# Setup phase: bank assignment, staging buffers and engine order for the last four W blocks, interleaved with the first convolution

A Trainium2 kernel in raw Bass, reviewed for correctness before it was run.

## The reference

~~~python
import numpy as np
import jax
import jax.numpy as jnp
def _softmax(x, axis=-1):
    return jax.nn.softmax(x, axis=axis)
def _gelu(x):
    return jax.nn.gelu(x, approximate=True)
def _silu(x):
    return jax.nn.silu(x)
def _sigmoid(x):
    return jax.nn.sigmoid(x)
def _layernorm(x, axis=-1, eps=1e-05):
    m = jnp.mean(x, axis=axis, keepdims=True)
    v = jnp.var(x, axis=axis, keepdims=True)
    return (x - m) / jnp.sqrt(v + eps)
def _scatter_add(tgt, idx, src, axis=0):
    return tgt.at[idx].add(src)
def _segment_sum(src, seg, n):
    return jax.ops.segment_sum(src, seg, n)
kernel_name = 'mk_adaln_ffn_d1_seqx_r4_71960d'
def setup_inputs(seed: int=0):
    np.random.seed(seed)
    _w = jnp.asarray
    def _rec_inputs():
        import jax
        import jax.numpy as jnp
        _rk = jax.random.key(seed)
        x = -0.000125 + 0.9999 * jax.random.normal(jax.random.fold_in(_rk, 1), (64, 64, 1024), jnp.float32)
        _lenS = 64 - jax.random.randint(jax.random.fold_in(_rk, 7), (64,), 0, max(1, 64 // 4) + 1, jnp.int32)
        _lenS2 = 64 - jax.random.randint(jax.random.fold_in(_rk, 8), (64,), 0, max(1, 64 // 4) + 1, jnp.int32)
        cond_128 = 0.0061147 + 1.02565 * jax.random.normal(jax.random.fold_in(_rk, 11), (64, 128), jnp.float32)
        fside_S_0 = -0.022604 + 0.987366 * jax.random.normal(jax.random.fold_in(_rk, 12), (64,), jnp.float32)
        return (x, cond_128, fside_S_0)
    x, cond_128, fside_S_0 = _rec_inputs()
    def _L0_cond_setup():
        import jax, jax.numpy as jnp
        import numpy as np
        from jax import lax
        N, C_IN, L = (32, 64, 1024)
        C_OUT, K, GROUPS = (64, 9, 4)
        C_DIM, PAD, STRIDE = (128, 4, 1)
        key = jax.random.key(seed)
        k1, k2, k3, k4, k5 = jax.random.split(key, 5)
        x = jax.random.normal(k1, (N, C_IN, L), dtype=jnp.float32)
        c = jax.random.normal(k2, (N, C_DIM), dtype=jnp.float32)
        weight = jax.random.normal(k3, (C_OUT, C_IN // GROUPS, K), dtype=jnp.float32)
        c_weight = jax.random.normal(k4, (C_OUT, C_DIM), dtype=jnp.float32)
        bias = jax.random.normal(k5, (C_OUT,), dtype=jnp.float32)
        return {'x': x, 'c': c, 'weight': weight, 'c_weight': c_weight, 'bias': bias}
    _L0_cond_all = _L0_cond_setup()
    _L0_cond_in = {k: v for k, v in _L0_cond_all.items() if k in ('weight', 'c_weight')}
    del _L0_cond_all
    def _L0_ffn_setup():
        import jax, jax.numpy as jnp
        import numpy as np
        C_CLAMP = 0.5
        EPS = 1e-06
        key = jax.random.key(seed)
        ks = jax.random.split(key, 6)
        B_, S, D, O, R, E = (4, 512, 1024, 1024, 16, 8)
        x = jax.random.normal(ks[0], (B_, S, D), dtype=jnp.float32)
        W = jax.random.normal(ks[1], (O, D), dtype=jnp.float32) * (1.0 / np.sqrt(D))
        b = jax.random.normal(ks[2], (O,), dtype=jnp.float32) * 0.01
        A = jax.random.normal(ks[3], (E, D, R), dtype=jnp.float32) * (1.0 / np.sqrt(D))
        Bm = jax.random.normal(ks[4], (E, R, O), dtype=jnp.float32) * (1.0 / np.sqrt(R))
        p_scores = jax.random.uniform(ks[5], (E,), dtype=jnp.float32)
        return {'x': x, 'W': W, 'b': b, 'A': A, 'B': Bm, 'p_scores': p_scores}
    _L0_ffn_all = _L0_ffn_setup()
    _L0_ffn_in = {k: v for k, v in _L0_ffn_all.items() if k in ('W', 'b', 'A', 'B', 'p_scores')}
    del _L0_ffn_all
    return {'x': x, 'cond_128': cond_128, 'fside_S_0': fside_S_0, 'L0_cond_weight': _L0_cond_in['weight'], 'L0_cond_c_weight': _L0_cond_in['c_weight'], 'L0_ffn_W': _L0_ffn_in['W'], 'L0_ffn_b': _L0_ffn_in['b'], 'L0_ffn_A': _L0_ffn_in['A'], 'L0_ffn_B': _L0_ffn_in['B'], 'L0_ffn_p_scores': _L0_ffn_in['p_scores']}
def reference(x, cond_128, fside_S_0, L0_cond_weight, L0_cond_c_weight, L0_ffn_W, L0_ffn_b, L0_ffn_A, L0_ffn_B, L0_ffn_p_scores):
    import jax
    import jax.numpy as jnp
    def _L0_cond_ref(x, c, weight, c_weight, bias):
        import jax, jax.numpy as jnp
        import numpy as np
        from jax import lax
        N, C_IN, L = (32, 64, 1024)
        C_OUT, K, GROUPS = (64, 9, 4)
        C_DIM, PAD, STRIDE = (128, 4, 1)
        out = lax.conv_general_dilated(x, weight, window_strides=(STRIDE,), padding=[(PAD, PAD)], dimension_numbers=('NCH', 'OIH', 'NCH'), feature_group_count=GROUPS)
        ctx = jnp.einsum('nd,od->no', c, c_weight)
        out = out + ctx[:, :, None] + bias[None, :, None]
        return out
    def _L0_ffn_ref(x, W, b, A, B, p_scores):
        import jax, jax.numpy as jnp
        import numpy as np
        C_CLAMP = 0.5
        EPS = 1e-06
        z = jnp.einsum('bsd,od->bso', x, W) + b
        u = jnp.einsum('bsd,edr->ebsr', x, A)
        m = jnp.einsum('ebsr,ero,e->bso', u, B, p_scores)
        norm_z = jnp.linalg.norm(z, axis=-1, keepdims=True)
        norm_m = jnp.linalg.norm(m, axis=-1, keepdims=True)
        gamma = jnp.minimum(C_CLAMP * norm_z / (norm_m + EPS), 1.0)
        return z + gamma * m
    x = x + _L0_ffn_ref(_L0_cond_ref(x, cond_128, L0_cond_weight, L0_cond_c_weight, fside_S_0), L0_ffn_W, L0_ffn_b, L0_ffn_A, L0_ffn_B, L0_ffn_p_scores)
    return x
_drawn_inputs = setup_inputs
def setup_inputs(seed=0):
    import zlib
    import numpy as np
    out = dict(_drawn_inputs(seed))
    spreads = {}
    factors = {'L0_ffn_b': 64.0}
    for name, (base, spread) in spreads.items():
        noise = np.random.default_rng([zlib.crc32(name.encode()), seed]).standard_normal(out[name].shape)
        drawn = base * np.exp(spread * noise) if base else spread * noise
        out[name] = jnp.asarray(drawn.astype(out[name].dtype))
    for name, factor in factors.items():
        out[name] = (out[name] * factor).astype(out[name].dtype)
    return out
~~~

## The kernel before

This version passed the check below.

~~~python
from contextlib import ExitStack
import concourse.bass as bass
from concourse import mybir
F32 = mybir.dt.float32
F32R = mybir.dt.float32r
BF16 = mybir.dt.bfloat16
ALU = mybir.AluOpType
ACT = mybir.ActivationFunctionType
AX_X = mybir.AxisListType.X
P = 128
BANK = 512
C_CLAMP = 0.5
EPS = 1e-6
def build(nc, x, cond, bias, conv_w, cond_w, ffn_w, ffn_b, ffn_a, ffn_bm, p_scores, out):
    N, C, L = x.shape
    CO, CI, K = conv_w.shape
    G = C // CI
    OG = CO // G
    PAD = K // 2
    S = P // CI
    J = L // S
    D = cond.shape[1]
    O = ffn_w.shape[0]
    E, _, R = ffn_a.shape
    ER = E * R
    NB = 4
    W2 = NB * C // P
    NT = NB // W2
    STEPS = N // NB
    XP = L + PAD
    JE = J + 2
    OB = O // P
    H = O // BANK
    SLOTS = 2 * S + S - 1
    Q0 = S // 4
    JB = J // 32
    KT = JB * Q0
    assert KT == S and J == P and OG * S == P and ER == P and S == 2 * PAD and H == 2 and G == NB == 4
    x_tiles = x.rearrange("(t w n) c l -> (t w) (n c) l", w=W2, n=NT)
    out_tiles = out.rearrange("(t w n) c l -> (t w) (n c) l", w=W2, n=NT)
    with ExitStack() as ctx:
        def sb(name, shape, dt=F32):
            return ctx.enter_context(nc.sbuf_tensor(name, shape, dt))
        def sem(name):
            return ctx.enter_context(nc.semaphore(name))
        wt_hi, wt_lo = (sb(f"wt_{h}", [P, S, O], F32R) for h in ("hi", "lo"))
        a_hi, a_lo = (sb(f"a_{h}", [P, S, ER], F32R) for h in ("hi", "lo"))
        pb_hi, pb_lo = (sb(f"pb_{h}", [P, O], F32R) for h in ("hi", "lo"))
        toep_hi, toep_lo = (sb(f"toep_{h}", [P, G, 2, P], F32R) for h in ("hi", "lo"))
        row_add = sb("row_add", [P, G, N])
        b_rows = sb("b_rows", [P, O])
        x_in = sb("x_in", [P, W2, XP])
        x_keep = sb("x_keep", [P, 2, W2, L])
        xq = sb("xq", [P, W2 * L])
        xe = sb("xe", [P, W2 * L])
        xs_hi, xs_lo = (sb(f"xs_{h}", [P, NB, G, JE], F32R) for h in ("hi", "lo"))
        y = sb("y", [P, 2, NB, J])
        yt = sb("yt", [P, 2, NB, J])
        yT_hi, yT_lo = (sb(f"yT_{h}", [P, 2, KT, W2 * P], F32R) for h in ("hi", "lo"))
        u_hi, u_lo = (sb(f"u_{h}", [P, W2 * P], F32R) for h in ("hi", "lo"))
        zb = sb("zb", [P, W2, O])
        squares = sb("squares", [P, O // 2])
        ident = sb("ident", [P, P])
        half = sb("half", [P, 2])
        ssq = sb("ssq", [P, W2, 2])
        norms = sb("norms", [P, W2, 2])
        den = sb("den", [P, W2])
        rden = sb("rden", [P, W2])
        gamma = sb("gamma", [P, W2])
        conv_nat = xe[0:CO, 0:CI * K]
        w_pad = sb("w_pad", [CO, SLOTS, CI])
        cond_nat = xe[0:N, CI * K:CI * K + D]
        cond_w_nat = xe[0:CO, CI * K + D:CI * K + 2 * D]
        w_spare = sb("w_spare", [P, BANK])
        condT = sb("condT", [D, N + CO])
        bias_nat = sb("bias_nat", [1, CO])
        p_nat = sb("p_nat", [1, E])
        p_wide = sb("p_wide", [1, ER])
        ones = sb("ones", [1, N])
        p_col = sb("p_col", [P, 1])
        wide = yt[:, :, :, :].rearrange("p b n j -> p b (n j)").rearrange("p b (g q o) -> p b g q o", g=G, q=S)
        cw_wide, bias_wide = wide[:, 0, :, :, :], wide[0:1, 1, :, :, :]
        a_nat = y[:, :, :, :].rearrange("p c n j -> p (c n j)").rearrange("p (e q r) -> p e q r", e=E, q=S)
        b_nat = zb[:, 1, :]
        w_slots = [zb[:, 0, :], zb[:, 1, :], x_keep[:, 0, 0, :], x_keep[:, 0, 1, :],
                   x_keep[:, 1, 0, :], x_keep[:, 1, 1, :], b_rows[:, :]]
        w_sorted = [v.rearrange("p (k x) -> p k x", k=KT // 2)
                    for v in (w_spare[:, :], squares[:, :], yt[:, 0, :, :].rearrange("p n j -> p (n j)"),
                              yt[:, 1, :, :].rearrange("p n j -> p (n j)"))]
        z_ps = ctx.enter_context(nc.psum_tensor("z_ps", [P, H, BANK], F32))
        m_ps = ctx.enter_context(nc.psum_tensor("m_ps", [P, H, BANK], F32))
        conv_ps = [ctx.enter_context(nc.psum_tensor(f"conv_ps{i}", [P, BANK], F32)) for i in range(3)]
        side = ctx.enter_context(nc.psum_tensor("side", [P, BANK], F32))
        toep_ps, a_ps = conv_ps[0:2], [conv_ps[2], side]
        w_banks = [z_ps[:, 0, :], z_ps[:, 1, :], m_ps[:, 0, :], m_ps[:, 1, :]]
        small_loaded, b_rows_loaded = sem("small_loaded"), sem("b_rows_loaded")
        a_loaded, b_loaded = sem("a_loaded"), sem("b_loaded")
        w_loaded = [sem(f"w_loaded{i}") for i in range(OB)]
        ident_zero, ident_ready, w_pad_zero, w_pad_ready = (
            sem(s) for s in ("ident_zero", "ident_ready", "w_pad_zero", "w_pad_ready"))
        consts_set = sem("consts_set")
        cond_turned, cond_copied, widened, toep_placed, rows_summed, rows_copied = (
            sem(s) for s in ("cond_turned", "cond_copied", "widened", "toep_placed", "rows_summed", "rows_copied"))
        toep_hi_ready, toep_ready = sem("toep_hi_ready"), sem("toep_ready")
        pool_sorted, act_sorted = sem("pool_sorted"), sem("act_sorted")
        w_turned, w_hi_ready, w_ready, w_late_ready = (
            sem(s) for s in ("w_turned", "w_hi_ready", "w_ready", "w_late_ready"))
        a_permuted, a_hi_ready, a_ready, pb_scaled, pb_hi_ready, pb_ready = (
            sem(s) for s in ("a_permuted", "a_hi_ready", "a_ready", "pb_scaled", "pb_hi_ready", "pb_ready"))
        conv_done, u_done, z_done, m_done = sem("conv_done"), sem("u_done"), sem("z_done"), sem("m_done")
        x_edge_hi, x_hi_ready, y_hi_ready, u_hi_ready, squared = (
            sem(s) for s in ("x_edge_hi", "x_hi_ready", "y_hi_ready", "u_hi_ready", "squared"))
        x_ended, x_turned, x_back, x_edge_lo, x_cleared = (
            sem(s) for s in ("x_ended", "x_turned", "x_back", "x_edge_lo", "x_cleared"))
        x_kept, x_lo_ready, conv_biased, y_turned, y_lo_ready, u_lo_ready = (
            sem(s) for s in ("x_kept", "x_lo_ready", "conv_biased", "y_turned", "y_lo_ready", "u_lo_ready"))
        z_biased, gamma_steps, out_ready = sem("z_biased"), sem("gamma_steps"), sem("out_ready")
        z_free, m_free = sem("z_free"), sem("m_free")
        x_added, norms_ready = sem("x_added"), sem("norms_ready")
        exchanged = sem("exchanged")
        x_loaded = [sem(f"x_loaded{w}") for w in range(W2)]
        stored = [[sem(f"stored{s}{w}") for w in range(W2)] for s in range(2)]
        block = ctx.enter_context(nc.Block())
        def steps(engine, step):
            with engine.Fori(0, STEPS // 2 - 1) as pair:
                step(pair * 2 + 1, 1, pair + 1)
                step(pair * 2 + 2, 0, pair + 1)
            step(STEPS - 1, 1, STEPS // 2)
        def is_last(t):
            return isinstance(t, int) and t == STEPS - 1
        def lower(v):
            return v[0:P // 2]
        def x_half(g0):
            return xq[:, :].rearrange("p (a jb g0 jf) -> p a g0 jb jf", jb=JB, g0=2, jf=32)[:, :, g0, :, :]
        x_column0 = lower(xq[:, :].rearrange("p (a jb g0 jf) -> p a g0 jb jf", jb=JB, g0=2, jf=32)[:, :, :, 0, 0])
        def xs_parts(v, g0):
            return v[:, :, :, 0:J].rearrange("p n (gp g0) (jb jf) -> p (n gp) g0 jb jf", g0=2, jf=32)[:, :, g0, :, :]
        def xs_last(v):
            return lower(v[:, :, :, J].rearrange("p n (gp g0) -> p (n gp) g0", g0=2))
        def toep_part(c, q0):
            hi, lo = (v[:, :, c, :].rearrange("p g (qq q0 o) -> p g qq q0 o", qq=4, q0=Q0)[:, :, :, q0, :]
                      for v in (toep_hi, toep_lo))
            nat = toep_ps[c][:, :].rearrange("p (q0 qq g o) -> p q0 g qq o", q0=Q0, qq=4, g=G)
            return hi, lo, nat[:, q0, :, :, :]
        POOL_SORTS, ACT_SORTS = (1, 3, 5, 7, 9, 11, 13), (0, 2, 4, 6, 8, 10, 12, 14, 15)
        def sorted_by(k):
            for sorts, signal in ((POOL_SORTS, pool_sorted), (ACT_SORTS, act_sorted)):
                if k in sorts:
                    return signal, sorts.index(k) + 1
        W_LATE = 2 * OB - 4
        def w_bank(k):
            return w_banks[k % 4 if k < W_LATE else 2 + k % 2]
        def bank_left(k):
            return (w_ready if k < W_LATE else w_hi_ready), k + 1
        def w_whole(k):
            w, a = divmod(k - W_LATE, 2)
            return x_keep[:, 1, w, a * BANK:(a + 1) * BANK].rearrange("p (q o) -> p q o", q=4)
        def w_part(v, k):
            ob, h = divmod(k, 2)
            return v[:, 4 * h:4 * h + 4, ob * P:(ob + 1) * P]
        def sort_w(engine, copy, k):
            ob, h = divmod(k, 2)
            engine.wait_ge(w_loaded[ob], 16)
            if k in (2, 3):
                engine.wait_ge(rows_summed, 1)
            if k >= len(w_sorted):
                engine.wait_ge(w_turned, k - len(w_sorted) + 1)
            for a in range(2):
                jb = 2 * h + a
                part = w_slots[ob % len(w_slots)][:, jb * 32 * S:(jb + 1) * 32 * S].rearrange("p (jf q) -> p q jf", q=S)
                dst = w_sorted[k % len(w_sorted)][:, a * Q0:(a + 1) * Q0, :].rearrange(
                    "p k (qq jf) -> p (k qq) jf", qq=4)
                last = copy(dst, part)
            last.then_inc(sorted_by(k)[0], 1)
        def add_x(engine, f, par, w):
            engine.wait_ge(z_biased, 4 * f + 2 * w + 2)
            engine.tensor_tensor(x_keep[:, par, w, :], x_keep[:, par, w, :], zb[:, w, :],
                                 ALU.add).then_inc(x_added, 1)
        @block.sync
        def _(sp):
            def load_x(tile, w):
                sp.dma_start(x_in[:, w, PAD:XP],
                             x_tiles[bass.ds(tile, 1), :, :].rearrange("a p l -> (a p) l")
                             ).then_inc(x_loaded[w], 16)
            def snapped(value):
                return value if isinstance(value, int) else sp.snap(value)
            def load_w(ob):
                sp.dma_start(w_slots[ob % len(w_slots)], ffn_w[ob * P:(ob + 1) * P, :]).then_inc(w_loaded[ob], 16)
            for w in range(W2):
                sp.sem_inc(stored[1][w], 16)
            for w in range(W2):
                load_x(w, w)
            sp.dma_start(conv_nat, conv_w.rearrange("o i k -> o (i k)")).then_inc(small_loaded, 16)
            sp.dma_start(cond_nat, cond).then_inc(small_loaded, 16)
            sp.dma_start(cond_w_nat, cond_w).then_inc(small_loaded, 16)
            sp.dma_start(bias_nat[:, :], bias.rearrange("(a o) -> a o", a=1)).then_inc(small_loaded, 16)
            sp.dma_start(p_nat[:, :], p_scores.rearrange("(a e) -> a e", a=1)).then_inc(small_loaded, 16)
            for ob in range(len(w_slots)):
                load_w(ob)
                if ob == OB // 2 - 1:
                    sp.dma_start(a_nat, ffn_a.rearrange("e (j q) r -> j e q r", q=S)).then_inc(a_loaded, 16)
            def load_next(t, w):
                tile, turned, kept = (snapped(v) for v in (W2 * t + W2 + w, 4 * t + 2 * w + 2, W2 * t + w + 1))
                sp.wait_ge(x_turned, turned)
                sp.wait_ge(x_kept, kept)
                load_x(tile, w)
            def exchange(t):
                first = isinstance(t, int) and t == 0
                turned, free = (snapped(v) for v in (4 * t + 4, t))
                sp.wait_ge(x_turned, turned)
                if not first:
                    sp.wait_ge(x_back, free)
                for a in range(4):
                    for b in range(4):
                        src = xq[32 * a:32 * a + 32, :].rearrange("p (w b x) -> p w b x", w=W2, b=4)
                        dst = xe[32 * b:32 * b + 32, :].rearrange("p (w a x) -> p w a x", w=W2, a=4)
                        sp.dma_start(dst[:, :, a, :], src[:, :, b, :]).then_inc(exchanged, 16)
            sp.wait_ge(cond_turned, 1)
            sp.wait_ge(w_pad_ready, 1)
            exchange(0)
            sp.wait_ge(w_turned, 2)
            load_w(OB - 1)
            for w in range(W2):
                load_next(0, w)
            sp.wait_ge(w_turned, 4)
            sp.dma_start(b_nat, ffn_bm.rearrange("e r o -> (e r) o")).then_inc(b_loaded, 16)
            sp.wait_ge(w_turned, 14)
            sp.dma_start(b_rows[:, :], ffn_b.rearrange("(a o) -> a o", a=1).partition_broadcast(P)
                         ).then_inc(b_rows_loaded, 16)
            def store(f, par, w):
                tile, whole = (snapped(v) for v in (W2 * f + w, W2 * f + w + 1))
                sp.wait_ge(out_ready, whole)
                sp.dma_start(out_tiles[bass.ds(tile, 1), :, :].rearrange("a p l -> (a p) l"),
                             x_keep[:, par, w, :]).then_inc(stored[par][w], 16)
            exchange(1)
            with sp.Fori(0, STEPS // 2 - 1) as pair:
                for par in (1, 0):
                    t = pair * 2 + (2 - par)
                    for w in range(W2):
                        load_next(t, w)
                    exchange(t + 1)
                    for w in range(W2):
                        store(t - 1, 1 - par, w)
            for w in range(W2):
                store(STEPS - 2, 0, w)
            for w in range(W2):
                store(STEPS - 1, 1, w)
            for w in range(W2):
                sp.wait_ge(stored[0][w], 16 * (STEPS // 2))
                sp.wait_ge(stored[1][w], 16 * (STEPS // 2) + 16)
        WARM0, WARM1, WARM2, WARM3 = 26, 16, 8, 20
        @block.tensor
        def _(pe):
            def three(ps, pairs, first=True, last=True):
                for i, (lh, ll, rh, rl) in enumerate(pairs):
                    for k, (a, b) in enumerate(((lh, rh), (lh, rl), (ll, rh))):
                        mm = pe.matmul(ps, a, b, start=(first and i == 0 and k == 0),
                                       stop=(last and i == len(pairs) - 1 and k == 2))
                return mm
            def conv(t, g):
                first = isinstance(t, int) and t == 0
                if g == 0:
                    pe.wait_ge(x_lo_ready, W2 * t + W2)
                if g == 3:
                    pe.wait_ge(conv_biased, 4 * t + 1)
                elif not first:
                    pe.wait_ge(conv_biased, 4 * t - 4 + (4, 2, 3)[g])
                three(conv_ps[g % 3][:, :].rearrange("p (n j) -> p n j", n=NB),
                      [(toep_hi[:, g, c, :], toep_lo[:, g, c, :],
                        xs_hi[:, :, g, c:c + J], xs_lo[:, :, g, c:c + J]) for c in range(2)]
                      ).then_inc(conv_done, 1)
            def u(f, par):
                pe.wait_ge(y_lo_ready, 4 * f + 4)
                three(side[:, 0:W2 * P],
                      [(a_hi[:, q, :], a_lo[:, q, :], yT_hi[:, par, q, :], yT_lo[:, par, q, :])
                       for q in range(KT)]).then_inc(u_done, 1)
            def z(f, par, w, h, part):
                if part == 0:
                    if h == H - 1:
                        pe.wait_ge(w_late_ready, 4)
                    pe.wait_ge(z_free, 4 * f + 2 * w + h + 1)
                rows, cols = slice(w * P, (w + 1) * P), slice(h * BANK, (h + 1) * BANK)
                mm = three(z_ps[:, h, :],
                           [(yT_hi[:, par, q, rows], yT_lo[:, par, q, rows],
                             wt_hi[:, q, cols], wt_lo[:, q, cols]) for q in (2 * part, 2 * part + 1)],
                           first=(part == 0), last=(part == 3))
                if part == 3:
                    mm.then_inc(z_done, 1)
            def m(f, w):
                if w == 0:
                    pe.wait_ge(pb_ready, 1)
                    pe.wait_ge(u_lo_ready, f + 1)
                pe.wait_ge(m_free, W2 * f + w + 1)
                rows = slice(w * P, (w + 1) * P)
                for h in range(H):
                    cols = slice(h * BANK, (h + 1) * BANK)
                    mm = three(m_ps[:, h, :],
                               [(u_hi[:, rows], u_lo[:, rows], pb_hi[:, cols], pb_lo[:, cols])])
                mm.then_inc(m_done, 1)
            def keep_warm(count):
                for _ in range(count):
                    pe.transpose(w_banks[0][:, 0:P], ident[:, :], ident[:, :])
            pe.wait_ge(ident_ready, 1)
            keep_warm(WARM0)
            pe.wait_ge(small_loaded, 16 * 5)
            pe.transpose(side[:, 0:N], cond_nat, ident[0:N, 0:N])
            pe.transpose(side[:, N:N + CO], cond_w_nat, ident[0:CO, 0:CO]).then_inc(cond_turned, 1)
            keep_warm(WARM1)
            pe.wait_ge(cond_copied, 1)
            pe.wait_ge(widened, 3)
            pe.wait_ge(consts_set, 1)
            for g in range(G):
                pe.matmul(side[:, N * g:N * (g + 1)], cw_wide[:, g, :, :].rearrange("d q o -> d (q o)"),
                          condT[:, 0:N], start=True, stop=False)
                pe.matmul(side[:, N * g:N * (g + 1)],
                          bias_wide[:, g, :, :].rearrange("d q o -> d (q o)"), ones[:, :],
                          start=False, stop=True)
            pe.matmul(a_ps[0][:, 0:2], p_wide[:, :], ones[:, 0:2], start=True, stop=True).then_inc(rows_summed, 1)
            def place_toep(c):
                pe.wait_ge(w_pad_ready, 1)
                for q in range(S):
                    first = S * c + S - 1 - q
                    mm = pe.matmul(toep_ps[c][:, q * CO:(q + 1) * CO],
                                   w_pad[:, first:first + S, :].rearrange("o k i -> o (k i)"),
                                   ident[0:CO, 0:CO], start=True, stop=True)
                mm.then_inc(toep_placed, 1)
            def permute_a(part):
                for jb in (2 * part, 2 * part + 1):
                    for q0 in range(Q0):
                        kt = jb * Q0 + q0
                        cols = slice(kt % 4 * ER, (kt % 4 + 1) * ER)
                        for qq in range(4):
                            mm = pe.matmul(a_ps[part][32 * qq:32 * qq + 32, cols], ident[:, 32 * jb:32 * jb + 32],
                                           a_nat[:, :, 4 * q0 + qq, :], start=True, stop=True)
                mm.then_inc(a_permuted, 1)
            def turn_w(k):
                pe.wait_ge(*sorted_by(k))
                if k >= 4:
                    pe.wait_ge(*bank_left(k - 4 if k < W_LATE else k - 2))
                for a in range(4):
                    tr = pe.transpose(w_bank(k)[:, a * P:(a + 1) * P], w_sorted[k % len(w_sorted)][:, a, :],
                                      ident[:, :])
                tr.then_inc(w_turned, 1)
            for k in range(8):
                turn_w(k)
                if k in (1, 3):
                    place_toep(k // 2)
            pe.wait_ge(a_loaded, 16)
            pe.wait_ge(rows_copied, 1)
            for part in range(2):
                permute_a(part)
            for k in range(8, 2 * OB):
                turn_w(k)
            keep_warm(WARM2)
            pe.wait_ge(toep_ready, 2)
            pe.wait_ge(a_ready, 2)
            for g in range(G):
                conv(0, g)
            keep_warm(WARM3)
            pe.wait_ge(w_ready, W_LATE)
            def step(t, par, turn):
                f, fp = t - 1, 1 - par
                u(f, fp)
                for part in range(4):
                    z(f, fp, 0, 0, part)
                for part in range(3):
                    z(f, fp, 0, 1, part)
                conv(t, 0)
                z(f, fp, 0, 1, 3)
                m(f, 0)
                conv(t, 1)
                z(f, fp, 1, 0, 0)
                conv(t, 2)
                z(f, fp, 1, 0, 1)
                conv(t, 3)
                for part in range(2, 4):
                    z(f, fp, 1, 0, part)
                for part in range(4):
                    z(f, fp, 1, 1, part)
                m(f, 1)
            steps(pe, step)
            u(STEPS - 1, 1)
            for w in range(W2):
                for h in range(H):
                    if (w, h) == (W2 - 1, H - 1):
                        m(STEPS - 1, w)
                    for part in range(4):
                        z(STEPS - 1, 1, w, h, part)
                if w < W2 - 1:
                    m(STEPS - 1, w)
        @block.scalar
        def _(act):
            def copy(dst, src):
                return act.activation(dst, src, ACT.Copy)
            def x_edge_high(t):
                act.wait_ge(x_back, t + 1)
                if not (isinstance(t, int) and t == 0):
                    act.wait_ge(conv_done, 4 * t)
                copy(xs_last(xs_hi), x_column0).then_inc(x_edge_hi, 1)
            def x_high(t, g0):
                act.wait_ge(x_cleared, t + 1)
                copy(xs_parts(xs_hi, g0), x_half(g0)).then_inc(x_hi_ready, 1)
            def y_high(t, par, g):
                act.wait_ge(y_turned, 4 * t + g + 1)
                yv = yT_hi[:, par, :, :].rearrange("p k (n g o) -> p g n k o", n=NB, g=G)
                copy(yv[:, g, :, :, :],
                     yt[:, g % 2, :, :].rearrange("p n (k o) -> p n k o", k=KT)).then_inc(y_hi_ready, 1)
            def u_high(f):
                act.wait_ge(u_done, f + 1)
                copy(u_hi[:, :], side[:, 0:W2 * P]).then_inc(u_hi_ready, 1)
            def square_z(f, w, after_m=False):
                if after_m:
                    act.wait_ge(squared, 4 * f + 2 * w + 1)
                act.wait_ge(z_biased, 4 * f + 2 * w + 2)
                act.activation(squares[:, :].bitcast(BF16), zb[:, w, :], ACT.Square,
                               accum_out=ssq[:, w, 0:1]).then_inc(squared, 1)
            def square_m(f, w, after_z=True):
                act.wait_ge(squared, 4 * f + 2 * w + after_z)
                act.wait_ge(m_done, W2 * f + w + 1)
                act.activation(squares[:, :].bitcast(BF16), m_ps[:, :, :].rearrange("p h c -> p (h c)"), ACT.Square,
                               accum_out=ssq[:, w, 1:2]).then_inc(squared, 1)
            def w_high(k):
                act.wait_ge(w_turned, k + 1)
                if k >= W_LATE:
                    copy(w_whole(k), w_bank(k).rearrange("p (q o) -> p q o", q=4))
                copy(w_part(wt_hi, k), w_bank(k).rearrange("p (q o) -> p q o", q=4)).then_inc(w_hi_ready, 1)
            def sort(k):
                sort_w(act, copy, k)
            def a_high(part):
                act.wait_ge(a_permuted, part + 1)
                copy(a_hi[:, 4 * part:4 * part + 4, :],
                     a_ps[part][:, :].rearrange("p (k x) -> p k x", x=ER)).then_inc(a_hi_ready, 1)
            def bias_conv(g):
                act.wait_ge(conv_done, g + 1)
                if g >= 2:
                    act.wait_ge(y_turned, g - 1)
                for n in range(NB):
                    last = act.activation(y[:, g % 2, n, :], conv_ps[g % 3][:, n * J:(n + 1) * J], ACT.Identity,
                                          bias=row_add[:, g, n:n + 1])
                last.then_inc(conv_biased, 1)
            def toep_high(c):
                act.wait_ge(toep_placed, c + 1)
                for q0 in range(Q0):
                    hi, _, nat = toep_part(c, q0)
                    last = copy(hi, nat)
                last.then_inc(toep_hi_ready, 1)
            act.wait_ge(cond_turned, 1)
            copy(condT[:, :], side[0:D, 0:N + CO]).then_inc(cond_copied, 1)
            act.wait_ge(cond_copied, 1)
            copy(cw_wide[:, :, :, :],
                 condT[:, N:N + CO].rearrange("d (g o) -> d g o", g=G).unsqueeze(2)
                 .to_broadcast([D, G, S, OG])).then_inc(widened, 1)
            act.wait_ge(small_loaded, 16 * 5)
            copy(bias_wide[:, :, :, :],
                 bias_nat[:, :].rearrange("a (g o) -> a g o", g=G).unsqueeze(2)
                 .to_broadcast([1, G, S, OG])).then_inc(widened, 1)
            copy(p_wide[:, :].rearrange("a (e r) -> a e r", e=E),
                 p_nat[:, :].unsqueeze(2).to_broadcast([1, E, R])).then_inc(widened, 1)
            act.wait_ge(w_pad_zero, 1)
            copy(w_pad[:, S - 1:S - 1 + K, :],
                 conv_nat.rearrange("o (i k) -> o k i", k=K)).then_inc(w_pad_ready, 1)
            sort(0)
            act.wait_ge(rows_summed, 1)
            copy(row_add[:, :, :], side[:, 0:G * N].rearrange("p (g n) -> p g n", g=G))
            copy(p_col[:, :], a_ps[0][:, 0:1]).then_inc(rows_copied, 1)
            for ob in range(4):
                sort(2 * ob + 2)
                w_high(2 * ob)
                w_high(2 * ob + 1)
                if ob < 2:
                    toep_high(ob)
            for w in range(W2):
                act.wait_ge(x_loaded[w], 16)
                copy(x_keep[:, 0, w, :], x_in[:, w, PAD:XP]).then_inc(x_kept, 1)
            for part in range(2):
                a_high(part)
            sort(10)
            x_edge_high(0)
            w_high(8)
            x_high(0, 0)
            w_high(9)
            sort(12)
            x_high(0, 1)
            w_high(10)
            w_high(11)
            sort(14)
            w_high(12)
            w_high(13)
            sort(15)
            bias_conv(0)
            bias_conv(1)
            y_high(0, 0, 0)
            bias_conv(2)
            y_high(0, 0, 1)
            w_high(14)
            bias_conv(3)
            y_high(0, 0, 2)
            y_high(0, 0, 3)
            w_high(15)
            act.wait_ge(b_loaded, 16)
            act.activation(b_nat, b_nat, ACT.Copy, scale=p_col[:, :]).then_inc(pb_scaled, 1)
            act.wait_ge(pb_scaled, 1)
            copy(pb_hi[:, :], b_nat).then_inc(pb_hi_ready, 1)
            x_edge_high(1)
            for g0 in range(2):
                x_high(1, g0)
            def step(t, par, turn):
                f = t - 1
                u_high(f)
                square_z(f, 0)
                y_high(t, par, 0)
                square_m(f, 0)
                for g in range(1, G):
                    y_high(t, par, g)
                square_z(f, 1)
                square_m(f, 1)
                if not is_last(t):
                    x_edge_high(t + 1)
                    for g0 in range(2):
                        x_high(t + 1, g0)
            steps(act, step)
            u_high(STEPS - 1)
            square_z(STEPS - 1, 0)
            square_m(STEPS - 1, 0)
            square_m(STEPS - 1, 1, after_z=False)
            square_z(STEPS - 1, 1, after_m=True)
        @block.vector
        def _(dve):
            def rest(dst, whole, high):
                return dve.tensor_tensor(dst, whole, high.bitcast(F32), ALU.subtract)
            def keep_x(t, par, w, stores):
                dve.wait_ge(x_loaded[w], 16 * t + 16)
                dve.wait_ge(stored[par][w], 16 * stores)
                dve.tensor_copy(x_keep[:, par, w, :], x_in[:, w, PAD:XP]).then_inc(x_kept, 1)
            def turn_x(t):
                first = isinstance(t, int) and t == 0
                for w in range(W2):
                    dve.wait_ge(x_loaded[w], 16 * t + 16)
                dve.tensor_copy(x_in[:, :, 0:PAD], x_in[:, :, L:XP]).then_inc(x_ended, 1)
                dve.wait_ge(x_ended, t + 1)
                if not first:
                    dve.wait_ge(x_lo_ready, 2 * t)
                for w in range(W2):
                    rows = x_in[:, w, 0:L].rearrange("p (jb jf sp s0) -> p s0 sp jb jf", jf=32, sp=4, s0=2)
                    turned = xq[:, w * L:(w + 1) * L].rearrange("p (b g0 s0 i) -> p s0 b g0 i", g0=2, s0=2, i=CI)
                    for s0 in range(2):
                        dve.transpose(turned[:, s0, :, :, :], rows[:, s0, :, :, :]).then_inc(x_turned, 1)
            def turn_back(t):
                dve.wait_ge(exchanged, 256 * t + 256)
                dve.transpose(xq[:, :], xe[:, :]).then_inc(x_back, 1)
            def x_edge_low(t):
                dve.wait_ge(x_edge_hi, t + 1)
                rest(xs_last(xs_lo), x_column0, xs_last(xs_hi)).then_inc(x_edge_lo, 1)
                dve.wait_ge(x_edge_lo, t + 1)
                dve.memset(x_column0, 0.0).then_inc(x_cleared, 1)
            def x_low(t, g0):
                dve.wait_ge(x_hi_ready, 2 * t + g0 + 1)
                rest(xs_parts(xs_lo, g0), x_half(g0), xs_parts(xs_hi, g0)).then_inc(x_lo_ready, 1)
            def conv_bias(t, g):
                dve.wait_ge(conv_done, 4 * t + g + 1)
                dve.wait_ge(y_turned, 4 * t + g - 1)
                dve.tensor_tensor(y[:, g % 2, :, :],
                                  conv_ps[g % 3][:, :].rearrange("p (n j) -> p n j", n=NB),
                                  row_add[:, g, bass.ds(t * NB, NB)].unsqueeze(2).to_broadcast([P, NB, J]),
                                  ALU.add).then_inc(conv_biased, 1)
            def turn_y(t, g):
                first = isinstance(t, int) and t == 0
                dve.wait_ge(conv_biased, 4 * t + g + 1)
                if not first or g >= 2:
                    dve.wait_ge(y_lo_ready, 4 * t + g - 1)
                dve.transpose(yt[:, g % 2, :, :].rearrange("p n j -> p (n j)"),
                              y[:, g % 2, :, :].rearrange("p n j -> p (n j)")).then_inc(y_turned, 1)
            def y_low(t, par, g):
                dve.wait_ge(y_hi_ready, 4 * t + g + 1)
                lo, hi = (v[:, par, :, :].rearrange("p k (n g o) -> p g n k o", n=NB, g=G)[:, g, :, :, :]
                          for v in (yT_lo, yT_hi))
                rest(lo, yt[:, g % 2, :, :].rearrange("p n (k o) -> p n k o", k=KT), hi).then_inc(y_lo_ready, 1)
            def biased_turned(t, g):
                conv_bias(t, g)
                turn_y(t, g)
            def u_low(f):
                dve.wait_ge(u_hi_ready, f + 1)
                rest(u_lo[:, :], side[:, 0:W2 * P], u_hi[:, :]).then_inc(u_lo_ready, 1)
            def z_bias(f, w, h):
                dve.wait_ge(z_done, 4 * f + 2 * w + h + 1)
                cols = slice(h * BANK, (h + 1) * BANK)
                dve.tensor_tensor(zb[:, w, cols], z_ps[:, h, :], b_rows[:, cols],
                                  ALU.add).then_inc(z_biased, 1)
                dve.wait_ge(z_biased, 4 * f + 2 * w + h + 1)
                dve.sem_inc(z_free, 1)
            def finish(f, par, w):
                tile = W2 * f + w
                dve.wait_ge(norms_ready, tile + 1)
                dve.tensor_scalar(den[:, w:w + 1], norms[:, w, 1:2], EPS, 1 / C_CLAMP,
                                  ALU.add, ALU.mult).then_inc(gamma_steps, 1)
                dve.wait_ge(gamma_steps, 3 * tile + 1)
                dve.reciprocal(rden[:, w:w + 1], den[:, w:w + 1]).then_inc(gamma_steps, 1)
                dve.wait_ge(gamma_steps, 3 * tile + 2)
                dve.tensor_scalar(gamma[:, w:w + 1], norms[:, w, 0:1], rden[:, w:w + 1], 1.0,
                                  ALU.mult, ALU.min).then_inc(gamma_steps, 1)
                dve.wait_ge(gamma_steps, 3 * tile + 3)
                dve.wait_ge(x_added, tile + 1)
                dve.scalar_tensor_tensor(x_keep[:, par, w, :], m_ps[:, :, :].rearrange("p h c -> p (h c)"),
                                         gamma[:, w:w + 1], x_keep[:, par, w, :],
                                         ALU.mult, ALU.add).then_inc(out_ready, 1)
                dve.wait_ge(out_ready, tile + 1)
                dve.sem_inc(m_free, 1)
            dve.sem_inc(z_free, 2)
            dve.sem_inc(m_free, 1)
            dve.memset(xs_hi[P // 2:P, :, :, J].bitcast(F32), 0.0)
            dve.memset(xs_lo[P // 2:P, :, :, J].bitcast(F32), 0.0)
            dve.memset(half[:, :], 0.5)
            dve.memset(ones[:, :], 1.0).then_inc(consts_set, 1)
            turn_x(0)
            def w_low(k):
                dve.wait_ge(w_hi_ready, k + 1)
                rest(w_part(wt_lo, k), w_bank(k).rearrange("p (q o) -> p q o", q=4),
                     w_part(wt_hi, k)).then_inc(w_ready, 1)
            def a_low(part):
                dve.wait_ge(a_hi_ready, part + 1)
                cols = (slice(None), slice(4 * part, 4 * part + 4))
                rest(a_lo[cols], a_ps[part][:, :].rearrange("p (k x) -> p k x", x=ER), a_hi[cols]
                     ).then_inc(a_ready, 1)
            def toep_low(c):
                dve.wait_ge(toep_hi_ready, c + 1)
                for q0 in range(Q0):
                    hi, lo, nat = toep_part(c, q0)
                    last = rest(lo, nat, hi)
                last.then_inc(toep_ready, 1)
            for k in range(8):
                w_low(k)
                if k in (1, 3):
                    toep_low(k // 2)
            turn_back(0)
            for part in range(2):
                a_low(part)
            x_edge_low(0)
            w_low(8)
            x_low(0, 0)
            w_low(9)
            x_low(0, 1)
            w_low(10)
            w_low(11)
            turn_x(1)
            turn_y(0, 0)
            for g in range(1, G):
                turn_y(0, g)
                y_low(0, 0, g - 1)
            y_low(0, 0, G - 1)
            dve.wait_ge(pb_hi_ready, 1)
            rest(pb_lo[:, :], b_nat, pb_hi[:, :]).then_inc(pb_ready, 1)
            dve.wait_ge(b_rows_loaded, 16)
            dve.wait_ge(w_late_ready, 4)
            turn_back(1)
            x_edge_low(1)
            for g0 in range(2):
                x_low(1, g0)
            def step(t, par, turn):
                f = t - 1
                for w in range(W2):
                    keep_x(t, par, w, turn)
                u_low(f)
                z_bias(f, 0, 0)
                if not is_last(t):
                    turn_x(t + 1)
                biased_turned(t, 0)
                z_bias(f, 0, 1)
                biased_turned(t, 1)
                y_low(t, par, 0)
                biased_turned(t, 2)
                y_low(t, par, 1)
                finish(f, 1 - par, 0)
                biased_turned(t, 3)
                y_low(t, par, 2)
                y_low(t, par, 3)
                z_bias(f, 1, 0)
                z_bias(f, 1, 1)
                if not is_last(t):
                    turn_back(t + 1)
                    x_edge_low(t + 1)
                finish(f, 1 - par, 1)
                if not is_last(t):
                    for g0 in range(2):
                        x_low(t + 1, g0)
            steps(dve, step)
            u_low(STEPS - 1)
            for w in range(W2):
                for h in range(H):
                    z_bias(STEPS - 1, w, h)
                if w == W2 - 1:
                    add_x(dve, STEPS - 1, 1, w)
                finish(STEPS - 1, 1, w)
        @block.gpsimd
        def _(pool):
            def roots(f, w):
                pool.wait_ge(squared, 4 * f + 2 * w + 2)
                pool.tensor_tensor(norms[:, w, :], ssq[:, w, :], half[:, :], ALU.pow).then_inc(norms_ready, 1)
            pool.memset(w_pad[:, :, :], 0.0).then_inc(w_pad_zero, 1)
            pool.memset(ident[:, :], 0.0).then_inc(ident_zero, 1)
            pool.wait_ge(ident_zero, 1)
            pool.affine_select(out=ident[:, :], in_=ident[:, :], compare_op=ALU.not_equal, fill=1.0, base=0,
                               pattern=[[-1, P]], channel_multiplier=1).then_inc(ident_ready, 1)
            for k in POOL_SORTS:
                sort_w(pool, pool.tensor_copy, k)
            for k in range(W_LATE, 2 * OB):
                pool.wait_ge(w_hi_ready, k + 1)
                pool.tensor_tensor(w_part(wt_lo, k), w_whole(k),
                                   w_part(wt_hi, k).bitcast(F32), ALU.subtract).then_inc(w_late_ready, 1)
            pool.wait_ge(consts_set, 1)
            with pool.Fori(0, STEPS // 2 - 1) as pair:
                for par in (1, 0):
                    t = pair * 2 + (2 - par)
                    for w in range(W2):
                        add_x(pool, t - 1, 1 - par, w)
                        roots(t - 1, w)
            for f, par in ((STEPS - 2, 0), (STEPS - 1, 1)):
                for w in range(W2):
                    if (f, w) != (STEPS - 1, W2 - 1):
                        add_x(pool, f, par, w)
                    roots(f, w)
_INS = ["x", "cond_128", "fside_S_0", "L0_cond_weight", "L0_cond_c_weight", "L0_ffn_W", "L0_ffn_b",
        "L0_ffn_A", "L0_ffn_B", "L0_ffn_p_scores"]
def kernel(**inputs):
    import numpy as np
    import concourse.bacc as bacc
    from concourse.bass_utils import run_bass_kernel_spmd
    nc = bacc.Bacc("TRN2", target_bir_lowering=False, num_devices=1)
    arrays, args = {}, []
    for name in _INS:
        a = np.ascontiguousarray(inputs[name])
        arrays[f"in_{name}"] = a
        args.append(nc.dram_tensor(f"in_{name}", a.shape, mybir.dt.from_np(a.dtype), kind="ExternalInput").ap())
    shape = inputs["x"].shape
    out = nc.dram_tensor("out", shape, F32, kind="ExternalOutput").ap()
    build(nc, *args, out)
    r = run_bass_kernel_spmd(nc, [arrays], core_ids=[0])
    return r.results[0]["out"]
~~~

## The change

The change lets the first convolution start before all of W has been transposed. The last four half-blocks of W (k = 12 to 15) each get a PSUM bank of their own: `z_ps` half 1, both halves of `m_ps`, and `conv_ps[1]`. The transposes of blocks 12 and 13 are threaded between the `conv(0, g)` groups, and those of 14 and 15 follow the four groups. Blocks 14 and 15 are sorted into the part of `x_keep` that later holds their unrounded copy, so `yt` is free earlier for the turned convolution output. ACT and DVE are reordered to match, and the warm-up transposes are resized and moved.

~~~diff
--- before.py
+++ after.py
@@ -148,28 +148,32 @@
                 if k in sorts:
                     return signal, sorts.index(k) + 1
         W_LATE = 2 * OB - 4
         def w_bank(k):
-            return w_banks[k % 4 if k < W_LATE else 2 + k % 2]
-        def bank_left(k):
-            return (w_ready if k < W_LATE else w_hi_ready), k + 1
+            return w_banks[k % 4] if k < W_LATE else (w_banks[1:] + [conv_ps[1]])[k - W_LATE]
+        def w_bank_free(k):
+            if k < W_LATE:
+                return w_ready, k - 3
+            return (w_ready, k - 2) if k < 2 * OB - 1 else (conv_biased, 2)
         def w_whole(k):
             w, a = divmod(k - W_LATE, 2)
             return x_keep[:, 1, w, a * BANK:(a + 1) * BANK].rearrange("p (q o) -> p q o", q=4)
+        def w_in_order(k):
+            return w_sorted[k % 4] if k < 2 * OB - 2 else w_whole(k)
         def w_part(v, k):
             ob, h = divmod(k, 2)
             return v[:, 4 * h:4 * h + 4, ob * P:(ob + 1) * P]
         def sort_w(engine, copy, k):
             ob, h = divmod(k, 2)
             engine.wait_ge(w_loaded[ob], 16)
             if k in (2, 3):
                 engine.wait_ge(rows_summed, 1)
-            if k >= len(w_sorted):
-                engine.wait_ge(w_turned, k - len(w_sorted) + 1)
+            if k >= 4:
+                engine.wait_ge(w_turned, k - 3 if k < 2 * OB - 2 else W_LATE)
             for a in range(2):
                 jb = 2 * h + a
                 part = w_slots[ob % len(w_slots)][:, jb * 32 * S:(jb + 1) * 32 * S].rearrange("p (jf q) -> p q jf", q=S)
-                dst = w_sorted[k % len(w_sorted)][:, a * Q0:(a + 1) * Q0, :].rearrange(
+                dst = w_in_order(k)[:, a * Q0:(a + 1) * Q0, :].rearrange(
                     "p k (qq jf) -> p (k qq) jf", qq=4)
                 last = copy(dst, part)
             last.then_inc(sorted_by(k)[0], 1)
         def add_x(engine, f, par, w):
@@ -247,9 +251,9 @@
                 store(STEPS - 1, 1, w)
             for w in range(W2):
                 sp.wait_ge(stored[0][w], 16 * (STEPS // 2))
                 sp.wait_ge(stored[1][w], 16 * (STEPS // 2) + 16)
-        WARM0, WARM1, WARM2, WARM3 = 26, 16, 8, 20
+        WARM0, WARM1, WARM2, WARM3 = 26, 16, 24, 16
         @block.tensor
         def _(pe):
             def three(ps, pairs, first=True, last=True):
                 for i, (lh, ll, rh, rl) in enumerate(pairs):
@@ -296,17 +300,17 @@
                     cols = slice(h * BANK, (h + 1) * BANK)
                     mm = three(m_ps[:, h, :],
                                [(u_hi[:, rows], u_lo[:, rows], pb_hi[:, cols], pb_lo[:, cols])])
                 mm.then_inc(m_done, 1)
-            def keep_warm(count):
+            def keep_warm(bank, count):
                 for _ in range(count):
-                    pe.transpose(w_banks[0][:, 0:P], ident[:, :], ident[:, :])
+                    pe.transpose(bank[:, 0:P], ident[:, :], ident[:, :])
             pe.wait_ge(ident_ready, 1)
-            keep_warm(WARM0)
+            keep_warm(w_banks[0], WARM0)
             pe.wait_ge(small_loaded, 16 * 5)
             pe.transpose(side[:, 0:N], cond_nat, ident[0:N, 0:N])
             pe.transpose(side[:, N:N + CO], cond_w_nat, ident[0:CO, 0:CO]).then_inc(cond_turned, 1)
-            keep_warm(WARM1)
+            keep_warm(w_banks[0], WARM1)
             pe.wait_ge(cond_copied, 1)
             pe.wait_ge(widened, 3)
             pe.wait_ge(consts_set, 1)
             for g in range(G):
@@ -335,12 +339,11 @@
                 mm.then_inc(a_permuted, 1)
             def turn_w(k):
                 pe.wait_ge(*sorted_by(k))
                 if k >= 4:
-                    pe.wait_ge(*bank_left(k - 4 if k < W_LATE else k - 2))
+                    pe.wait_ge(*w_bank_free(k))
                 for a in range(4):
-                    tr = pe.transpose(w_bank(k)[:, a * P:(a + 1) * P], w_sorted[k % len(w_sorted)][:, a, :],
-                                      ident[:, :])
+                    tr = pe.transpose(w_bank(k)[:, a * P:(a + 1) * P], w_in_order(k)[:, a, :], ident[:, :])
                 tr.then_inc(w_turned, 1)
             for k in range(8):
                 turn_w(k)
                 if k in (1, 3):
@@ -348,17 +351,21 @@
             pe.wait_ge(a_loaded, 16)
             pe.wait_ge(rows_copied, 1)
             for part in range(2):
                 permute_a(part)
-            for k in range(8, 2 * OB):
+            for k in range(8, W_LATE):
                 turn_w(k)
-            keep_warm(WARM2)
             pe.wait_ge(toep_ready, 2)
+            keep_warm(conv_ps[0], WARM2)
             pe.wait_ge(a_ready, 2)
             for g in range(G):
                 conv(0, g)
-            keep_warm(WARM3)
+                if g < 2:
+                    turn_w(W_LATE + g)
+            for k in (14, 15):
+                turn_w(k)
             pe.wait_ge(w_ready, W_LATE)
+            keep_warm(w_banks[0], WARM3)
             def step(t, par, turn):
                 f, fp = t - 1, 1 - par
                 u(f, fp)
                 for part in range(4):
@@ -475,29 +482,27 @@
             for part in range(2):
                 a_high(part)
             sort(10)
             x_edge_high(0)
+            x_high(0, 0)
+            x_high(0, 1)
             w_high(8)
-            x_high(0, 0)
             w_high(9)
             sort(12)
-            x_high(0, 1)
+            bias_conv(0)
             w_high(10)
             w_high(11)
             sort(14)
-            w_high(12)
-            w_high(13)
-            sort(15)
-            bias_conv(0)
             bias_conv(1)
             y_high(0, 0, 0)
+            sort(15)
             bias_conv(2)
             y_high(0, 0, 1)
-            w_high(14)
             bias_conv(3)
             y_high(0, 0, 2)
             y_high(0, 0, 3)
-            w_high(15)
+            for k in range(W_LATE, 2 * OB):
+                w_high(k)
             act.wait_ge(b_loaded, 16)
             act.activation(b_nat, b_nat, ACT.Copy, scale=p_col[:, :]).then_inc(pb_scaled, 1)
             act.wait_ge(pb_scaled, 1)
             copy(pb_hi[:, :], b_nat).then_inc(pb_hi_ready, 1)
@@ -631,18 +636,18 @@
                 w_low(k)
                 if k in (1, 3):
                     toep_low(k // 2)
             turn_back(0)
+            x_edge_low(0)
+            for part in range(2):
+                x_low(0, part)
             for part in range(2):
                 a_low(part)
-            x_edge_low(0)
             w_low(8)
-            x_low(0, 0)
             w_low(9)
-            x_low(0, 1)
+            turn_x(1)
             w_low(10)
             w_low(11)
-            turn_x(1)
             turn_y(0, 0)
             for g in range(1, G):
                 turn_y(0, g)
                 y_low(0, 0, g - 1)
~~~

## The check

The check is the build for the chip, then a run in the instruction-level simulator with its race detector on. The run must end, and the outputs must be finite and agree with the reference within bounds. The ways it can end:

A. it passes
B. a data race: two accesses to the same memory (SBUF, PSUM or DRAM) that nothing orders, a PSUM bank conflict among them
C. a semaphore race: a wait that different increments can meet, or an increment or clear that is not ordered with a wait and can change what the wait sees
D. deadlock or hang: instructions wait on each other for ever, whether the build finds the cycle, the simulator stops, or the run times out
E. NaN or inf turns up in an output or on the way
F. wrong values: finite, but they differ from the reference by more than the check allows
G. a read of memory that was never written or still holds another tile's data, or an access out of bounds
H. the build refuses the kernel: no space, an operand or instruction that the hardware rules do not allow, or a check of the builder such as low-precision accumulation
I. the chip stops the program with an error

## The review, before the run

`W_LATE` is 12, and `w_bank` now gives 12→z1, 13→m0, 14→m1, 15→`conv_ps[1]`.

**PSUM banks, previous reader.**
- z1 was last used by k=9. `(w_ready, k - 2)` is 10, which is `w_low(9)` done, and that follows `w_high(9)`.
- m0 was used by k=10 (wait 11), and m1 by k=11 (wait 12). Both are exact.
- `conv_ps[1]` was read by `bias_conv(1)`, whose increment brings `conv_biased` to 2, the value waited for.
- For k < 12, `k - 3` equals the old value.

**PSUM banks, next writer.**
- z1 is written by `z(..., h=1)`, which first waits `w_late_ready` 4. That implies `w_hi_ready` 16, so all ACT reads of the late banks are done.
- `m(0, 0)` and `conv(1, 1)` come later on PE than that wait. `conv(1, 1)`'s own wait, `conv_biased` 2, would not cover `w_high(15)`. The order in `step` does: z(0,1) part 0 precedes `conv(t, 1)`.
- z0 is warmed only after `w_ready` 12, so `w_low(8)` is done.
- `keep_warm(conv_ps[0], WARM2)` follows `toep_ready` 2, so both readers of the Toeplitz bank are finished. `conv(0, 0)` then opens with start=True.
- `conv(0, 2)` reuses `a_ps[0]` after `a_ready` 2.

**Staging.**
- `w_in_order(14)` and `(15)` are the halves of `x_keep[:, 1, 1, :]`, which is slot 5 (W block 5, k=10 and 11). Both sorts wait `w_turned` 12, so `sort(10)` and Pool's `sort(11)` have finished reading.
- Their source is slot 0, `zb[:, 0, :]`, so source and destination do not overlap.
- `w_high(14)` and `w_high(15)` overwrite the same bytes after `w_turned` 15 and 16, once PE has read them.
- `keep_x(1, ...)` comes after DVE's `w_late_ready` 4.
- `yt` was last a W buffer for k=10 and 11. DVE reaches `turn_y(0, 0)` after `w_low(11)`, hence after `w_turned` 12.
- `b_rows` is loaded at `w_turned` 14, after `sort(12)` and `sort(13)`.

**Deadlock trace.**
- `turn_w(8..11)` need `w_ready` 5 to 8, supplied before DVE reaches `turn_back(0)`.
- `conv(0, 0)` needs x_low and a_low. ACT issues `a_high`, `x_edge_high` and both `x_high` before blocking on `w_high(8)`.
- `bias_conv(0)` needs only `conv(0, 0)`. `turn_w(12)` needs `sort(12)`, which precedes `bias_conv(0)`, and `w_low(9)`. `conv(0, 1)` follows.
- `turn_w(13)` needs `w_low(10)`, which needs `w_high(10)`, placed after `bias_conv(0)`. DVE's `turn_x(1)` before it needs x loads that SP issues after only `w_turned` 2, `x_turned` 4 and `x_kept` 2.
- `turn_w(14)` needs `sort(14)` and `w_low(11)`. `turn_w(15)` needs `sort(15)`, which follows `y_high(0, 0, 0)`, which needs `turn_y(0, 0)`. That needs only `conv_biased` 1.
- `w_high(12..15)` come after all of these on ACT. Pool and DVE then proceed. No cycle.

**Counts.** ACT sorts stay nine in the order 0,2,…,14,15, so `act_sorted` reaches 8 for k=14 and 9 for k=15. `w_ready` ends at 12, `w_hi_ready` and `w_turned` at 16. `conv_biased` 2 can only come from ACT's first two increments, because DVE's begin in the step loop.

**x path.** `turn_x(1)` moved earlier, but it still waits `x_lo_ready` 2, so ACT and DVE are finished with `xq`. `exchange(0)` was already complete at `turn_back(0)`.

**Numerics.** The same hi/lo split and the same subtraction on Pool; nothing changes in value.

**Shapes.** `w_whole` is [128, 4, 128], like the `w_sorted` views, so the slice and rearrange in `sort_w` hold.

**Least trusted.** `[conv_ps[1]]` enters the bank list as a tensor handle, while its neighbours are sliced views. `w_high(15)` calls `w_bank(k).rearrange(...)` directly on it; elsewhere the code writes `conv_ps[...][:, :]` first. If the handle had no such method, the build would stop there. The handle is expected to offer the same reshaping as its full view, so this is a residual risk.

Chances: A 78%, B 6%, C 1%, D 3%, E 1%, F 2%, G 1%, H 7%, I 1%.

Forecast: A.

## The result

The version passed the check.

## An earlier try

An earlier version of this change failed with a data race:

~~~text
PsumBankConflict: PSUM bank conflict (core 0): Activation READ(z_ps) and the earlier PE WRITE(z_ps) both use PSUM bank 0, partitions 0-31, and nothing orders them: the earlier instruction is PE instruction #162 and engine Activation is only synchronized with PE instructions through #137. Two engines may not access one 2048-byte PSUM bank within the same 32-partition quadrant at the same time, reads included and whether or not their bytes overlap (here partitions 0-127 on PE and 0-127 on Activation): the bank is one single-ported RAM per partition and the hardware does not arbitrate. On trn2 the NEFF runs to completion and NRT reports TRAINIUM_NC_ERROR_TYPE_PSUM_COLLISION (NRT_EXEC_COMPLETED_WITH_ERR, code 1004), a colliding read can return corrupted data and a colliding Activation or DVE write is mostly dropped; measured for every pairing of a PE write, an Activation read or write and a DVE read or write in one block, clean across quadrants and across banks. Order the two with a semaphore wait, or put them on different banks. (neuron-cc's scheduler fences such pairs, in a pass concourse does not run; Tile serializes the accesses to each PSUM bank.)
[cut]
~~~

From that version to this one:

~~~diff
--- before.py
+++ after.py
@@ -301,15 +301,15 @@
                     mm = three(m_ps[:, h, :],
                                [(u_hi[:, rows], u_lo[:, rows], pb_hi[:, cols], pb_lo[:, cols])])
                 mm.then_inc(m_done, 1)
-            def keep_warm(count):
+            def keep_warm(bank, count):
                 for _ in range(count):
-                    pe.transpose(w_banks[0][:, 0:P], ident[:, :], ident[:, :])
+                    pe.transpose(bank[:, 0:P], ident[:, :], ident[:, :])
             pe.wait_ge(ident_ready, 1)
-            keep_warm(WARM0)
+            keep_warm(w_banks[0], WARM0)
             pe.wait_ge(small_loaded, 16 * 5)
             pe.transpose(side[:, 0:N], cond_nat, ident[0:N, 0:N])
             pe.transpose(side[:, N:N + CO], cond_w_nat, ident[0:CO, 0:CO]).then_inc(cond_turned, 1)
-            keep_warm(WARM1)
+            keep_warm(w_banks[0], WARM1)
             pe.wait_ge(cond_copied, 1)
             pe.wait_ge(widened, 3)
             pe.wait_ge(consts_set, 1)
@@ -354,8 +354,8 @@
                 permute_a(part)
             for k in range(8, W_LATE):
                 turn_w(k)
-            keep_warm(WARM2)
             pe.wait_ge(toep_ready, 2)
+            keep_warm(conv_ps[0], WARM2)
             pe.wait_ge(a_ready, 2)
             for g in range(G):
                 conv(0, g)
@@ -363,8 +363,8 @@
                     turn_w(W_LATE + g)
             for k in (14, 15):
                 turn_w(k)
-            keep_warm(WARM3)
             pe.wait_ge(w_ready, W_LATE)
+            keep_warm(w_banks[0], WARM3)
             def step(t, par, turn):
                 f, fp = t - 1, 1 - par
                 u(f, fp)
~~~

## Which parts matter

Each of these was run through the same check:

- the change without its part at lines 166 to 171 (from `if k >= len(w_sorted):`) of the kernel before: failed with a data race ("RaceCondition: Single-core race (core 0) / WRITE(yt) without proper synchronization with prior op WRITE(yt) which is Activation instruction #49, but this WRITE is only synchronized with Activation instructions through #48. / Prior Instruction I-1356 : ACT Activation wait:S[w_turned]>=11 out=[dt.float32@yt_set:[[1024, 128], [1, 256]]] in=[dt.float32@zb_set:[[2048, 128], [1, 8], [8, 32]], 0, 1, 0] func=ActivationFunctionType.Copy ")

## Why

The change holds because each place that lost an order by moving code was given another. The runs shown decide two of these places. The rest is read from the code.

**Warm-up bank.** In the kernel before, `keep_warm(WARM2)` wrote `z_ps` half 0 after `turn_w(15)`. `turn_w(12)` had already waited `bank_left(10)`, which is `w_ready` 11, so `w_high(8)` and `w_low(8)` had finished with that bank. The earlier try left the warm-up after `turn_w(11)`, and the highest W wait there was `w_ready` 8. Block 8 sits in half 0, so ACT's `w_high(8)` was unordered with the warm-up writes. This agrees with the reported conflict on bank 0 between an ACT read and a PE write of `z_ps`.

The passing version writes `keep_warm(conv_ps[0], WARM2)` after `pe.wait_ge(toep_ready, 2)`. That bank's last readers were `toep_high(0)` and `toep_low(0)`, and both lie behind that semaphore. The next writer is `conv(0, 0)` on the same engine. `WARM3` moved after `w_ready` 12, but `turn_w(12)`'s wait for 10 and `turn_w(14)`'s for 12 already covered half 0. By the code, that move was not what cured the conflict; it was not run alone.

**`yt`.** Before, `sort(14)` and `sort(15)` stood ahead of `bias_conv(0)` on ACT, and their transposes stood ahead of `conv(0, 0)` on PE. The wait of `turn_y(0, 0)` for `conv_biased` 1 therefore covered them. Now `sort(14)` follows `bias_conv(0)`. With the `sort_w` part left out, it writes `w_sorted[14 % 4]`, which is `yt[:, 0]`, after `w_turned` 14 - 4 + 1 = 11. The tool printed that wait and a 256-element write at `yt`.

The other write is most likely `turn_y(0, 0)`. DVE's last wait on ACT before it is `w_hi_ready` 12, from `w_high(11)`, directly ahead of `sort(14)`. That fits "through #48" against #49. With `w_in_order`, blocks 14 and 15 never touch `yt`. Its last W users are blocks 10 and 11, and `w_low(11)` puts DVE after their transposes.

**New staging.** `w_whole(14)` and `w_whole(15)` are the halves of `x_keep[:, 1, 1, :]`, which is load slot 5, the source of blocks 10 and 11. The wait of `W_LATE`, `w_turned` 12, puts both of those sorts first. Keeping the old formula `k - 3` would give 11 for block 14 and 12 for block 15. By the code that would still be ordered: block 14 writes columns 0 to 511, while Pool's `sort(11)` reads columns 512 to 1023, and ACT's `w_high(11)`, just ahead of `sort(14)`, has already waited `w_turned` 12. Not run.

**Late banks.** `w_bank_free` asks for `w_ready` 10, 11 and 12 for blocks 12 to 14, matching former owners 9, 10 and 11 exactly. One less would let PE write while DVE still reads; not run. Block 15 waits `conv_biased` 2, after `bias_conv(1)` has read `conv_ps[1]`.

On the way out, the wait of `conv(1, 1)` is also `conv_biased` 2, which says nothing about `w_high(15)`. The order comes from `pe.wait_ge(w_late_ready, 4)` in `z(f, fp, 0, 1, 0)`, which PE executes earlier in `step`, and again from `conv(1, 0)`, whose `x_lo_ready` 4 needs `x_high(1, 1)`, issued on ACT after `w_high(15)`. Moving `conv(t, 1)` ahead of both would expose the bank; not run.

**What is not settled.** Only the `sort_w` part was removed alone. The bank waits, the ACT and DVE reordering and the `WARM3` move were not tested separately.

## On a chip

A simulator pass does not show that the new order is faster or that the warm-ups do their work: the Trainium skill, page "TensorE: Matmul & The Clock Gate", says transpose-mode does not count as PE-busy the same way for the clock gate. No chip run is shown.

## The review in hindsight

The forecast was right, and two steps carried it. "`keep_warm(conv_ps[0], WARM2)` follows `toep_ready` 2, so both readers of the Toeplitz bank are finished" is what separates this version from the earlier try. "`yt` was last a W buffer for k=10 and 11" is the step that closes the `yt` race that the run without the `sort_w` part shows; "DVE reaches `turn_y(0, 0)` after `w_low(11)`, hence after `w_turned` 12" then covers those two blocks. The review also saw that `conv(1, 1)`'s own wait is too weak for `w_high(15)`, and found a wait in `z` that covers it.

The real flaw is in the ranking. The least trust went to `[conv_ps[1]]` being a handle rather than a sliced view, with 7% on H, and the build took it. The fragile places were orderings that the old program order had supplied for free: the warm-up bank and the reuse of `yt`. Asking why the diff moved the warm-up calls, and what `turn_w(12)` used to guarantee for them, would have put the least trust there.

## What to carry to other kernels

When work is moved later on one engine, list every instruction that relied on its waits, including dummy ones such as warm-up transposes whose output nobody reads. The Trainium skill, page "PSUM — Partial Sum Buffer", makes a bank and quadrant the unit of conflict, so a throwaway write counts like any other. When a staging write moves past the signal that a buffer's next writer waits for, either move the staging elsewhere or add a wait. For each borrowed buffer, check at least both ends: every engine's last access before the loan against the loan's first write, and the loan's last access against the first write after it.
